# A change to a kernel

A Trainium2 kernel in raw Bass. Each change is traced through the code before it is run; then its result is given, and at the end why.

## The inputs

From the reference program:

~~~python
kernel_name = 'mk_decoder_postln_d1_seqx_r4_506d6e'
~~~

The reference program's inputs, by name, type and shape:

~~~text
x: float32 [32, 128, 256]
ctx_1024: float32 [32, 128, 256]
L0_attn_W_xproj: float32 [96, 256]
L0_attn_W_dt: float32 [256, 64]
L0_attn_b_dt: float32 [256]
L0_attn_A_log: float32 [256, 16]
L0_xattn_Wq: float32 [256, 256]
L0_xattn_Wk: float32 [256, 256]
L0_xattn_Wv: float32 [256, 256]
L0_xattn_Wo: float32 [256, 256]
L0_xattn_ln_gamma: float32 [256]
L0_xattn_ln_beta: float32 [256]
L0_ffn_Wg: float32 [256, 8]
L0_ffn_W1: float32 [8, 256, 1024]
L0_ffn_b1: float32 [8, 1024]
L0_ffn_W2: float32 [8, 1024, 256]
L0_ffn_b2: float32 [8, 256]
~~~

## The kernel

This version passes the check below. Parts that the changes do not touch are left out, as marked.

~~~python
from contextlib import ExitStack
import numpy as np
import concourse.bass as bass
from concourse import mybir
F32 = mybir.dt.float32
BF16 = mybir.dt.bfloat16
F32R = mybir.dt.float32r
I32 = mybir.dt.int32
ALU = mybir.AluOpType
ACT = mybir.ActivationFunctionType
AX = mybir.AxisListType
ds = bass.ds
P = 128
BATCH, SEQ, D = 32, 128, 256
T = BATCH * SEQ
KH = D // P
NT = T // P
NS, R = 16, 64
HEADS, DK = 16, 16
EXPERTS, FF = 8, 1024
TOPK = min(max(int(T * 2 / EXPERTS), 1), T)
EPS = 1e-5
ROW = D + EXPERTS
GB = 4
GT = GB * SEQ
# ... lines 26 to 31 stand in the diff
    dve.tensor_tensor(part[:, 0, :], even, odd, ALU.add)
    dve.tensor_tensor(part[:, 1, :], even, odd, ALU.subtract)
    dve.tensor_tensor(part[:, 2, :], stats[:, :, 2], stats[:, :, 5], ALU.add).then_inc(done, 1)
    dve.wait_ge(done, 3 * before + 1)
    dve.tensor_scalar(mean[:], part[:, 0, :], 0.5, None, ALU.mult)
    dve.scalar_tensor_tensor(part[:, 3, :], part[:, 1, :], 0.25, part[:, 1, :], ALU.mult, ALU.mult).then_inc(done, 1)
    dve.wait_ge(done, 3 * before + 2)
    dve.scalar_tensor_tensor(var[:], part[:, 2, :], 1.0 / D, part[:, 3, :], ALU.mult, ALU.add).then_inc(done, 1)
class Scope:
# ... lines 41 to 43 left out
    def sb(self, name, shape, dt=F32):
        return self.ctx.enter_context(self.nc.sbuf_tensor(f"{self.tag}_{name}", shape, dt))
    def ps(self, name, shape, dt=F32):
        return self.ctx.enter_context(self.nc.psum_tensor(f"{self.tag}_{name}_ps", shape, dt))
# ... lines 48 to 68 stand in the diff
        z_log = s.sb("z_log", [P, KH, GT])
# ... lines 70 to 77 stand in the diff
        stats = s.sb("stats", [P, GB, 6])
        moment = s.sb("moment", [P, GB, 2])
        scaled = s.sb("scaled", [P, GB])
        shift = s.sb("shift", [P, GB])
        zero = s.sb("zero", [P, GB])
# ... lines 83 to 90 stand in the diff
        proj_loaded = s.sem("proj_loaded")
        const_loaded = s.sem("const_loaded")
        x_loaded = [s.sem(f"x_loaded{i}") for i in range(2)]
        zeroed = s.sem("zeroed")
# ... lines 95 to 103 stand in the diff
        z_log_ready = s.sem("z_log_ready")
# ... lines 105 to 115 stand in the diff
        y_started = s.sem("y_started")
        y_copied = s.sem("y_copied")
# ... lines 118 to 121 left out
        scaled_ready = s.sem("scaled_ready")
        shift_ready = s.sem("shift_ready")
# ... lines 124 to 130 stand in the diff
                sp.dma_start(w_proj[:], w_proj_dram).then_inc(proj_loaded, 16)
                sp.dma_start(w_bc[:], w_bc_dram).then_inc(proj_loaded, 16)
                sp.dma_start(xT[0][:], xT_dram[:, :, 0:GT]).then_inc(x_loaded[0], 16)
# ... lines 134 to 149 stand in the diff
                    g = 2 * i + par
                    pe.wait_ge(x_loaded[par], 16 * (i + 1))
# ... lines 152 to 181 stand in the diff
                        last = pe.matmul(y_ps[k][:], ident[0][:], hc[:, n % RING, k, :], start=False, stop=(n == NS - 1))
                    last.then_inc(hc_summed, 1)
                def start_y(i, par):
# ... lines 185 to 188 left out
                    last.then_inc(y_started, 1)
                def turn(g):
# ... lines 191 to 193 left out
                    for j in range(GB):
                        for k in range(KH):
                            c = (j % 2) * D + k * P
                            last = pe.transpose(m_ps[j // 2][:, c:c + P], yT[:, k, j * P:(j + 1) * P], ident[0][:])
                    last.then_inc(turned, 1)
# ... lines 199 to 226 stand in the diff
                with pe.Fori(0, GROUPS // 2 - 1) as i:
                    group(i, 0)
# ... lines 229 to 236 stand in the diff
                    for k in range(KH):
                        c = (j % 2) * D + k * P
                        last = pe.transpose(m_ps[j // 2][:, c:c + P], yT[:, k, j * P:(j + 1) * P], ident[0][:])
                last.then_inc(turned, 1)
# ... lines 241 to 254 stand in the diff
                        act.wait_ge(z_log_ready, g)
                        act.wait_ge(delta_ready, g)
                    for k in range(KH):
                        act.activation(z_abs[:, k, :], m_ps[k][:], ACT.Abs, bias=b_dt[:, k:k + 1]).then_inc(z_abs_ready, 1)
                        act.activation(z_pos[:, k, :], m_ps[k][:], ACT.Relu, bias=b_dt[:, k:k + 1]).then_inc(z_pos_ready, 1)
# ... lines 260 to 262 left out
                def softplus_log(g, first=False):
                    act.wait_ge(z_exp_ready, g + 1)
# ... lines 265 to 277 stand in the diff
                def inv_std(g):
                    act.wait_ge(mv_ready, g + 1)
# ... lines 280 to 283 left out
                def normalise(g):
                    act.wait_ge(shift_ready, g + 1)
                    for j in range(GB):
                        last = act.activation(x1[:, ds(GB * g + j, 1), :].rearrange("p o d -> p (o d)"),
# ... lines 288 to 298 stand in the diff
                        q = STEPS * g + n
                        if n + 2 < STEPS:
                            decays(par, q + 2, n + 2)
                        elif not final:
# ... lines 303 to 334 stand in the diff
                softplus_exp(0)
                softplus_log(0, first=True)
                act.wait_ge(a_ready, 2)
                act.wait_ge(zeroed, 3)
# ... lines 339 to 344 stand in the diff
                group(GROUPS // 2 - 1, 0)
                group(GROUPS // 2 - 1, 1, final=True)
                copy_y(GROUPS)
                inv_std(GROUPS)
# ... lines 349 to 377 stand in the diff
                                               drive_ps[k][:], 0.0, ALU.mult, ALU.add).then_inc(scanned, 1)
                def statistics(g):
                    dve.wait_ge(turned, g + 2)
                    for j in range(GB):
                        last = dve.bn_stats(stats[:, j, :], m_ps[j // 2][:, (j % 2) * D:(j % 2 + 1) * D])
                    last.then_inc(stats_ready, 1)
                    dve.wait_ge(stats_ready, g + 1)
                    dve.wait_ge(shift_ready, g)
                    dve.sem_inc(stats_seen, 1)
# ... lines 387 to 417 stand in the diff
            @block.gpsimd
            def _(pool):
                def step_sizes(i, par, first=False):
                    g = 2 * i + par
                    pool.wait_ge(z_log_ready, g + 1)
                    pool.wait_ge(z_pos_ready, 2 * (g + 1))
# ... lines 424 to 441 stand in the diff
                                       c_sb[:, n % RING, :].unsqueeze(1).broadcast_to([P, KH, GT]), ALU.mult).then_inc(hc_ready, 1)
# ... lines 443 to 464 stand in the diff
                group(GROUPS // 2 - 1, 0)
                group(GROUPS // 2 - 1, 1, final=True)
                shifts(GROUPS)
# ... lines 468 to 472 left out
        last = pe.matmul(out, a_lo, b_hi, start=False, stop=stop and n == len(pairs) - 1, skip_group_check=True)
# ... lines 474 to 485 left out
def attention_phase(nc, x1, ident, gate_all, const, ctxT_dram, table_dram, acc_dram, choice, row, row_stored, finished):
    with ExitStack() as ctx:
        s = Scope(nc, ctx, "attn")
        (q_w_hi, q_w_lo), (kv_w_hi, kv_w_lo), (o_w_hi, o_w_lo) = const.w_parts
        w_g, norm, affine, pick, eps, ident_bf = const.w_g, const.norm, const.affine, const.pick, const.eps, const.ident_bf
# ... lines 491 to 493 left out
        ctxT = [s.sb(f"ctxT{i}", [P, KH, P]) for i in range(2)]
# ... lines 495 to 554 left out
        with nc.Block() as block:
            @block.sync
            def _(sp):
                def load_ctx(q):
                    since(sp, m["ctx_ready"], q.b - 1)
                    sp.dma_start(ctxT[q.parity][:], ctxT_dram[:, :, ds(q.b * SEQ, SEQ)]).then_inc(ctx_loaded[q.parity], 16)
                def store(q):
                    sp.wait_ge(m["gate_ready"], q.b + 1)
                    sp.dma_start(table_dram[ds(q.b * SEQ, SEQ), :], row[q.parity][:]).then_inc(row_stored[q.parity], 16)
                    sp.dma_start(acc_dram[ds(q.b * SEQ, SEQ), :], row[q.parity][:, 0:D]).then_inc(row_stored[q.parity], 16)
# ... lines 565 to 573 left out
            def _(pool):
                def copy_x1(q):
                    since(pool, m["x1_turned"], q.b - 1)
                    pool.tensor_copy(x1b[q.parity][:], x1[:, ds(GB + q.b, 1), :].rearrange("p o d -> p (o d)")).then_inc(m["x1b_ready"], 1)
                def split_ctx(q):
                    pool.wait_ge(ctx_loaded[q.parity], 16 * (q.half + 1))
                    since(pool, m["kv_ready"], q.b - 1)
                    pool.sem_inc(m["ctx_seen"], 1)
                    pool.tensor_copy(ctx_hi[q.parity][:], ctxT[q.parity][:]).then_inc(m["ctx_high"], 1)
                    pool.wait_ge(m["ctx_high"], q.b + 1)
                    pool.tensor_tensor(ctx_lo[q.parity][:], ctxT[q.parity][:], ctx_hi[q.parity][:].bitcast(F32), ALU.subtract).then_inc(m["ctx_ready"], 1)
                def halve_q(q):
                    pool.wait_ge(m["qk_ready"], q.b + 1)
                    since(pool, m["s_ready"], 4 * q.b)
                    pool.sem_inc(m["qb_seen"], 1)
# ... lines 589 to 591 left out
                def round_k(q):
                    since(pool, m["st_ready"], 4 * (q.b - 1))
                    pool.sem_inc(m["k_seen"], 1)
# ... lines 595 to 597 left out
                def rest_of_q(q):
                    pool.wait_ge(m["q_high"], q.b + 1)
                    pool.tensor_tensor(q_lo[q.parity][:], qT[q.parity][:], q_hi[q.parity][:].bitcast(F32), ALU.subtract).then_inc(m["qk_low"], 1)
                def rest_of_k(q):
                    pool.wait_ge(m["k_high"], q.b + 1)
                    pool.tensor_tensor(k_lo[q.parity][:], kT[q.parity][:], k_hi[q.parity][:].bitcast(F32), ALU.subtract).then_inc(m["qk_low"], 1)
                def normalise(q):
                    pool.wait_ge(m["o_rstd_ready"], q.b + 1)
                    since(pool, row_stored[q.parity], 32 * q.half)
                    pool.sem_inc(m["o_rstd_seen"], 1)
                    pool.tensor_scalar(row[q.parity][:, 0:D], res[:], o_mv[:, 0:1], o_rstd[:, 0:1], ALU.subtract,
                                       ALU.mult).then_inc(m["x2_ready"], 1)
                def round_mix(q):
                    pool.wait_ge(m["mix_ready"], q.b + 1)
                    since(pool, m["o_ready"], q.b)
                    pool.sem_inc(m["mix_seen"], 1)
                    pool.tensor_copy(mixT_hi[:], mixT[:]).then_inc(m["mixT_high"], 1)
                def rest_of_mix(q):
                    pool.wait_ge(m["mixT_high"], q.b + 1)
                    pool.tensor_tensor(mixT_lo[:], mixT[:], mixT_hi[:].bitcast(F32), ALU.subtract).then_inc(m["mixT_ready"], 1)
# ... lines 618 to 646 left out
            def _(pe):
# ... lines 648 to 674 left out
                def scores(q):
                    pe.wait_ge(m["qkb_ready"], 2 * (q.b + 1))
                    since(pe, m["exp_done"], 4 * q.b)
                    for k in range(KH):
                        for e in range(2):
                            c = (2 * k + e) * P
                            for j in range(4):
                                rows = slice(32 * j, 32 * j + 32)
# ... lines 683 to 690 left out
                def shifted_scores(q, k):
# ... lines 692 to 694 left out
                    for n, (kx, qx) in enumerate(((k_hi, q_hi), (k_hi, q_lo), (k_lo, q_hi))):
                        for j in range(4):
                            rows = slice(32 * j, 32 * j + 32)
# ... lines 698 to 700 left out
                def subtract_top(q):
                    pe.wait_ge(m["top_ready"], q.b + 1)
                    for k in range(KH):
                        for e in range(2):
                            c = (2 * k + e) * P
                            for j in range(4):
                                rows = slice(32 * j, 32 * j + 32)
# ... lines 708 to 934 left out
        self.w_g = s.sb("w_g", [P, KH, EXPERTS])
        self.norm = s.sb("norm", [P, 2, KH])
        self.even_odd = s.sb("even_odd", [P, 2])
        self.affine = s.sb("affine", [P, 2, 2, KH])
        self.pick = s.sb("pick", [P, HEADS, P], BF16)
# ... lines 940 to 967 left out
        self.before = s.sb("before", [P, P])
# ... lines 969 to 975 left out
class Weights:
    PIECES = 8
# ... lines 978 to 990 left out
    def piece(self, number, parity):
        first = number < self.PIECES
# ... lines 993 to 1033 left out
        bits_i, bits_f, same, before, place = const.bits_i, const.bits_f, const.same, const.before, const.place
# ... lines 1035 to 1249 left out
        self.part = self.number % 2
# ... lines 1251 to 1254 left out
def expert_phase(nc, ident, weights, inputs, lists_dram, table_dram, acc_dram, w1_dram, b1_dram, w2_dram, b2_dram):
    FT = FF // P
    ST = TOPK // P
    HS = ST // 2
    W = HS * P
    PIECES = weights.PIECES
    LAG = 2
    RING_H = 4
    with ExitStack() as ctx:
# ... lines 1264 to 1275 left out
        rows = [s.sb(f"rows{i}", [P, HS, D]) for i in range(2)]
# ... lines 1277 to 1293 left out
        rows_ready = s.sem("rows_ready")
        waited = inputs.waited
        PAIRS = EXPERTS // 2
        def halves(eng, half):
            half(Half(0, 0), before=False)
            for n in range(1, 4):
                half(Half(0, n))
            with eng.Fori(1, PAIRS - 1) as i:
                for n in range(4):
                    half(Half(i, n))
            for n in range(3):
                half(Half(PAIRS - 1, n))
            half(Half(PAIRS - 1, 3), after=False)
        def has_next_expert(h):
            return not (isinstance(h.pair, int) and h.pair == PAIRS - 1 and h.parity == 1)
        with nc.Block() as block:
            @block.sync
            def _(sp):
                def load(pair, par, first=False):
# ... lines 1313 to 1321 left out
                    if not first:
                        sp.wait_ge(rows_ready, ST * (e - 1))
                    sp.dma_start(b2[par][:], b2_dram[ds(e, 1)].broadcast_to([P, D])).then_inc(b2_loaded[par], 16)
# ... lines 1325 to 1332 left out
            def _(pool):
# ... lines 1334 to 1343 left out
                def scatter(h):
                    for t in range(HS):
                        pool.wait_ge(rows_ready, HS * h.u + t + 1)
# ... lines 1347 to 1349 left out
                        pool.sem_inc(waited, 1)
# ... lines 1351 to 1371 left out
            def _(pe):
# ... lines 1373 to 1378 left out
                def first(h, f):
# ... lines 1380 to 1418 left out
            def _(act):
# ... lines 1420 to 1426 left out
                def round_hidden(h, f):
                    act.wait_ge(gelu_done, FT * h.u + f + 1)
                    since(act, hid_used, FT * h.u + f + 1 - RING_H)
                    act.activation(hid_hi[:, f % RING_H, :], hid[:, f % 2, :], ACT.Copy).then_inc(hid_high, 1)
# ... lines 1431 to 1439 left out
            def _(dve):
                def rest_of_hidden(h, f):
                    dve.wait_ge(hid_high, FT * h.u + f + 1)
                    dve.tensor_tensor(hid_lo[:, f % RING_H, :], hid[:, f % 2, :], hid_hi[:, f % RING_H, :].bitcast(F32),
                                      ALU.subtract).then_inc(hid_ready, 1)
                def take_gates(h):
                    for part in range(2):
                        dve.wait_ge(gathered[h.parity][part], 16 * HS * (h.pair + 1))
                    dve.tensor_copy(gate[h.parity][:], xg[h.parity][:, :, ds(D + h.expert, 1)].rearrange("p s o -> p (s o)")).then_inc(gate_ready, 1)
                def split_rows(h, k):
# ... lines 1450 to 1452 left out
                    dve.tensor_tensor(x_lo[h.part][:, k, :], t_ps[k][:], x_hi[h.part][:, k, :].bitcast(F32), ALU.subtract).then_inc(x_ready, 1)
                def weigh(h):
# ... lines 1455 to 1457 left out
                    for b in range(2):
                        dve.tensor_tensor(rows[h.part][:, 2 * b:2 * b + 2, :], o_ps[2 * h.part + b][:].rearrange("p (t d) -> p t d", d=D),
                                          b2[h.parity][:].unsqueeze(1).broadcast_to([P, 2, D]), ALU.add).then_inc(biased, 1)
                    dve.wait_ge(gate_ready, h.expert + 1)
                    for t in range(HS):
# ... lines 1463 to 1465 left out
                        dve.tensor_scalar(rows[h.part][:, t, :], rows[h.part][:, t, :], gate[h.parity][:, n:n + 1], None,
                                          ALU.mult).then_inc(rows_ready, 1)
# ... lines 1468 to 1486 left out
def final_phase(nc, acc_dram, out_dram):
# ... lines 1488 to 1490 left out
    with ExitStack() as ctx:
# ... lines 1492 to 1510 left out
        def rows(dram, c):
            return dram[c * P * C:(c + 1) * P * C, :].rearrange("(p t) d -> p t d", t=C)
        with nc.Block() as block:
            @block.sync
            def _(sp):
                for c in range(CHUNKS):
                    sp.dma_start(a[:, c, :, :], rows(acc_dram, c)).then_inc(loaded[c], 16)
                for c in range(CHUNKS):
                    sp.wait_ge(normed_act, c + 1)
                    sp.wait_ge(normed_pool, c + 1)
                    sp.dma_start(rows(out_dram, c), o[:, c, :, :]).then_inc(stored, 16)
                sp.wait_ge(stored, 16 * CHUNKS)
            @block.vector
            def _(dve):
# ... lines 1525 to 1534 left out
                def shifts(c):
                    dve.wait_ge(rstd_ready, c + 1)
                    dve.scalar_tensor_tensor(shift[:, c, :], moment[:, c, :, 0], -1.0, rstd[:, c, :], ALU.mult, ALU.mult).then_inc(shift_ready, 1)
# ... lines 1538 to 1562 left out
            def _(pool):
                for c in range(CHUNKS):
                    pool.wait_ge(shift_ready, c + 1)
# ... lines 1566 to 1575 stand in the diff
        ident = s.sb("ident", [P, P])
        gate_all = s.sb("gate_all", [P, 2, EXPERTS, NT // 2])
        row = [s.sb(f"row{i}", [P, ROW]) for i in range(2)]
        row_stored = [s.sem(f"row_stored{i}") for i in range(2)]
        choice = ChoiceConstants(s, bits_i, bits_f, same, before, iota, place)
# ... lines 1581 to 1587 stand in the diff
            inputs = ExpertInput(Scope(nc, back, "input"))
            choose_phase(nc, ident, gate_all, row_stored, lists, table, choice, weights, inputs, w1, w2)
            expert_phase(nc, ident, weights, inputs, lists, table, acc, w1, b1, w2, b2)
        final_phase(nc, acc, out)
def kernel(x, ctx_1024, L0_attn_W_xproj, L0_attn_W_dt, L0_attn_b_dt, L0_attn_A_log, L0_xattn_Wq, L0_xattn_Wk,
           L0_xattn_Wv, L0_xattn_Wo, L0_xattn_ln_gamma, L0_xattn_ln_beta, L0_ffn_Wg, L0_ffn_W1, L0_ffn_b1,
           L0_ffn_W2, L0_ffn_b2):
    import ml_dtypes
    import concourse.bacc as bacc
    from concourse.bass_utils import run_bass_kernel_spmd
    def halves(a):
# ... lines 1599 to 1609 stand in the diff
    place = np.zeros((P, 1 + NT), np.float32)
    place[:, 0] = np.arange(P)
    for parity in range(2):
        place[:, 1 + parity * 16:1 + (parity + 1) * 16] = 2 * np.arange(16) + parity
    head_of = np.arange(P) // DK % 2
    even_odd = np.stack([head_of == 0, head_of == 1], axis=1).astype(np.float32)
    pick = np.zeros((P, HEADS, P), ml_dtypes.bfloat16)
    for h in range(HEADS):
        strip, k, e = h % 8 // 2, h // 8, h % 2
        pick[32 * strip + 2 * k + e, h, :] = -1
# ... lines 1620 to 1630 stand in the diff
        "w_kv": halves(np.concatenate([np.asarray(L0_xattn_Wk).T, np.asarray(L0_xattn_Wv).T], axis=1)),
        "w_o": halves(np.asarray(L0_xattn_Wo).T),
        "w_g": halves(np.asarray(L0_ffn_Wg)),
        "norm": np.ascontiguousarray(np.stack([np.asarray(a).reshape(KH, P) for a in (L0_xattn_ln_gamma, L0_xattn_ln_beta)]).transpose(2, 0, 1)),
        "even_odd": even_odd,
        "pick": pick,
        "bits_i": np.tile(bits, (P, 1, 1)),
        "bits_f": np.tile(bits[:-1, 0].astype(np.float32), (P, 1)),
        "same": same.astype(np.float32),
        "before": (same & (np.arange(P)[:, None] < np.arange(P)[None, :])).astype(np.float32),
        "iota": np.tile(np.arange(32, dtype=np.float32), (P, 1)),
# ... lines 1642 to 1653 left out
~~~

## The check

Each version is built for the chip and then run in the instruction-level simulator with its race detector on. The run must end, and the outputs must be finite and agree with the reference within bounds. A version can fail by a data race, a semaphore race, a deadlock, NaN or inf, wrong values, a read of memory that it has not written, or a refusal by the build. The simulator fills memory that was never written with NaN and refuses most reads of bytes that still belong to an earlier tile. The race detector takes semaphore waits and drains, with what follows from them, as order. Queue order serves between TensorE's matmuls and transposes, except in the row-tile case below; on another engine it does not order a compute instruction's write after an earlier compute instruction's read, whatever the distance. It also counts as data races, when nothing orders them, two engines on one PSUM bank and 32-partition quadrant, reads included; two matmuls from different row tiles of one tiling mode into one bank and quadrant; and two Pool instructions in which different Q7 cores both read or both write the same 16 partitions, the cores being counted from each operand's start partition. A wait on an engine's compute instruction covers its earlier compute instructions. Most reads of SBUF or PSUM bytes last written under another tensor's name are refused, padding included.

## Change 1, to the kernel above

~~~diff
--- before.py
+++ after.py
@@ -26,6 +26,8 @@
 GROUPS = T // GT
 RING = 4
 STEPS = NS
+LAG = 3
+POOL_STEPS = (2, 6, 9, 14)
 def merge_moments(dve, stats, stats_ready, stats_count, part, mean, var, done, before):
     even, odd = stats[:, :, 1], stats[:, :, 4]
     dve.wait_ge(stats_ready, stats_count)
@@ -48,21 +50,18 @@
     def sem(self, name):
         self.sems.append(self.ctx.enter_context(self.nc.semaphore(f"{self.tag}_{name}")))
         return self.sems[-1]
-def scan_phase(nc, x1, ident, xT_dram, w_proj_dram, w_bc_dram, w_dt_dram, b_dt_dram, a_log_dram, sel_dram, attention):
+def scan_phase(nc, x1, ident, xT_dram, w_proj_dram, w_bc_dram, w_dt_dram, b_dt_dram, a_log_dram, bc_dram, attention):
     with ExitStack() as ctx:
         s = Scope(nc, ctx, "scan")
         w_proj = s.sb("w_proj", [P, KH, R])
-        w_bc = s.sb("w_bc", [P, KH, 96])
+        w_bc = s.sb("w_bc", [P, KH, 2 * NS])
         w_dt = s.sb("w_dt", [R, D])
         b_dt = s.sb("b_dt", [P, KH])
         a_log = s.sb("a_log", [P, KH, NS])
         a_exp = s.sb("a_exp", [P, KH, NS])
         a_neg = s.sb("a_neg", [P, KH, NS])
-        sel = s.sb("sel", [96, 2 * NS, P], BF16)
         xT = [s.sb(f"xT{i}", [P, KH, GT]) for i in range(2)]
-        bcs = [s.sb(f"bcs{i}", [96, GT], BF16) for i in range(2)]
-        bc_rest = s.sb("bc_rest", [96, GT])
-        bc_mid = s.sb("bc_mid", [96, GT], BF16)
+        rows = s.sb("rows", [2 * NS, GT])
         dt_low = s.sb("dt_low", [R, GT])
         z_abs = s.sb("z_abs", [P, KH, GT])
         z_exp = s.sb("z_exp", [P, KH, GT])
@@ -70,8 +69,10 @@
         z_pos = s.sb("z_pos", [P, KH, GT])
         delta = [s.sb(f"delta{i}", [P, KH, GB, SEQ]) for i in range(2)]
         dx = [s.sb(f"dx{i}", [P, KH, GT]) for i in range(2)]
+        drive = s.sb("drive", [P, KH, GT])
         decay = s.sb("decay", [P, RING, KH, GB, SEQ])
         state = s.sb("state", [P, RING, KH, GT])
+        b_sb = s.sb("b_sb", [P, RING, GT])
         c_sb = s.sb("c_sb", [P, RING, GT])
         hc = s.sb("hc", [P, RING, KH, GT])
         yT = s.sb("yT", [P, KH, GT])
@@ -83,8 +84,7 @@
         ln_var = s.sb("ln_var", [P, GB])
         rstd = s.sb("rstd", [P, GB])
         eps = s.sb("eps", [P, 1])
-        b_ps = s.ps("b", [P, 512])
-        c_ps = s.ps("c", [P, 512])
+        dx_ps = [s.ps(f"dx{i}", [P, 512]) for i in range(KH)]
         drive_ps = [s.ps(f"drive{i}", [P, 512]) for i in range(KH)]
         y_ps = [s.ps(f"y{i}", [P, 512]) for i in range(KH)]
         m_ps = [s.ps(f"m{i}", [P, 512]) for i in range(2)]
@@ -95,9 +95,10 @@
         a_ready = s.sem("a_ready")
         proj_ready = s.sem("proj_ready")
         dt_copied = s.sem("dt_copied")
-        bc_high = s.sem("bc_high")
-        bc_step = s.sem("bc_step")
-        bcs_ready = s.sem("bcs_ready")
+        rows_ready = s.sem("rows_ready")
+        rows_stored = s.sem("rows_stored")
+        b_loaded = [s.sem(f"b_loaded{i}") for i in range(RING)]
+        c_loaded = [s.sem(f"c_loaded{i}") for i in range(RING)]
         z_ready = s.sem("z_ready")
         z_abs_ready = s.sem("z_abs_ready")
         z_exp_ready = s.sem("z_exp_ready")
@@ -105,11 +106,11 @@
         z_pos_ready = s.sem("z_pos_ready")
         delta_ready = s.sem("delta_ready")
         dx_ready = s.sem("dx_ready")
+        dx_copied = s.sem("dx_copied")
         decay_ready = s.sem("decay_ready")
-        b_ready = s.sem("b_ready")
-        c_ready = s.sem("c_ready")
-        c_copied = s.sem("c_copied")
         drive_ready = s.sem("drive_ready")
+        drive_made = s.sem("drive_made")
+        drive_copied = s.sem("drive_copied")
         scanned = s.sem("scanned")
         hc_ready = s.sem("hc_ready")
         hc_summed = s.sem("hc_summed")
@@ -124,7 +125,13 @@
         lv_ready = s.sem("lv_ready")
         rstd_ready = s.sem("rstd_ready")
         normed = s.sem("normed")
-        consts = 5
+        consts = 4
+        def pool_drives(g, n):
+            return len(POOL_STEPS) * g + len([x for x in POOL_STEPS if x <= n])
+        def dve_drives(g, n):
+            return KH * ((STEPS - len(POOL_STEPS)) * g + len([x for x in range(n + 1) if x not in POOL_STEPS]))
+        def slot_use(g, n):
+            return 16 * (STEPS // RING * g + n // RING + 1)
         with nc.Block() as block:
             @block.sync
             def _(sp):
@@ -134,16 +141,60 @@
                 sp.dma_start(w_dt[:], w_dt_dram).then_inc(const_loaded, 16)
                 sp.dma_start(b_dt[:], b_dt_dram).then_inc(const_loaded, 16)
                 sp.dma_start(a_log[:], a_log_dram).then_inc(const_loaded, 16)
-                sp.dma_start(sel[:], sel_dram).then_inc(const_loaded, 16)
                 sp.dma_start(ident[0][:], ident[1]).then_inc(const_loaded, 16)
+                def store_rows(i, par):
+                    g = 2 * i + par
+                    sp.wait_ge(rows_ready, g + 1)
+                    sp.dma_start(bc_dram[par], rows[:]).then_inc(rows_stored, 16)
+                def load_b(i, par, n, first=False):
+                    g = 2 * i + par
+                    if n == 0:
+                        sp.wait_ge(rows_stored, 16 * (g + 1))
+                    if not first:
+                        back, m = (g, n - RING) if n >= RING else (g - 1, n - RING + STEPS)
+                        if m in POOL_STEPS:
+                            sp.wait_ge(drive_made, pool_drives(back, m))
+                        else:
+                            sp.wait_ge(drive_ready, dve_drives(back, m))
+                    sp.dma_start(b_sb[:, n % RING, :], bc_dram[par, n:n + 1, :].broadcast_to([P, GT])).then_inc(b_loaded[n % RING], 16)
+                def load_c(i, par, n):
+                    g = 2 * i + par
+                    if n == 0:
+                        sp.wait_ge(rows_stored, 16 * (g + 1))
+                    sp.wait_ge(hc_ready, STEPS * g + n + 1)
+                    sp.dma_start(c_sb[:, n % RING, :], bc_dram[par, NS + n:NS + n + 1, :].broadcast_to([P, GT])
+                                 ).then_inc(c_loaded[n % RING], 16)
+                def group(i, par, fetch, final=False):
+                    g = 2 * i + par
+                    for n in range(STEPS):
+                        if n == STEPS - RING - 1 and not final:
+                            store_rows(i + par, 1 - par)
+                        ahead = n + RING
+                        if ahead < STEPS:
+                            load_b(i, par, ahead)
+                        elif not final:
+                            load_b(i + par, 1 - par, ahead - STEPS)
+                        ahead = n + RING - 1
+                        if ahead < STEPS:
+                            load_c(i, par, ahead)
+                        elif not final:
+                            load_c(i + par, 1 - par, ahead - STEPS)
+                        if n == STEPS - 2 and fetch:
+                            sp.wait_ge(y_started, g + 1)
+                            sp.wait_ge(dx_ready, g + 1)
+                            sp.dma_start(xT[par][:], xT_dram[:, :, ds((g + 2) * GT, GT)]).then_inc(x_loaded[par], 16)
+                store_rows(0, 0)
+                for n in range(RING):
+                    load_b(0, 0, n, first=True)
                 sp.dma_start(xT[1][:], xT_dram[:, :, GT:2 * GT]).then_inc(x_loaded[1], 16)
+                for n in range(RING - 1):
+                    load_c(0, 0, n)
                 attention.load(sp)
-                with sp.Fori(1, GROUPS // 2) as i:
-                    for par in range(2):
-                        g = 2 * i + par
-                        sp.wait_ge(y_started, g - 1)
-                        sp.wait_ge(dx_ready, g - 1)
-                        sp.dma_start(xT[par][:], xT_dram[:, :, ds(g * GT, GT)]).then_inc(x_loaded[par], 16)
+                with sp.Fori(0, GROUPS // 2 - 1) as i:
+                    group(i, 0, True)
+                    group(i, 1, True)
+                group(GROUPS // 2 - 1, 0, False)
+                group(GROUPS // 2 - 1, 1, False, final=True)
             @block.tensor
             def _(pe):
                 def project(i, par, first=False):
@@ -152,30 +203,16 @@
                     if not first:
                         pe.wait_ge(normed, g + 1)
                     for k in range(KH):
-                        pe.matmul(m_ps[0][0:R, :], w_proj[:, k, :], xT[par][:, k, :], start=(k == 0), stop=(k == KH - 1))
-                    for k in range(KH):
-                        last = pe.matmul(m_ps[1][0:96, :], w_bc[:, k, :], xT[par][:, k, :], start=(k == 0), stop=(k == KH - 1))
+                        pe.matmul(m_ps[1][0:2 * NS, :], w_bc[:, k, :], xT[par][:, k, :], start=(k == 0), stop=(k == KH - 1))
+                    for k in range(KH):
+                        last = pe.matmul(m_ps[0][0:R, :], w_proj[:, k, :], xT[par][:, k, :], start=(k == 0), stop=(k == KH - 1))
                     last.then_inc(proj_ready, 1)
-                def step_size(i, par):
-                    g = 2 * i + par
+                def step_size(g):
                     pe.wait_ge(dt_copied, g + 1)
-                    pe.wait_ge(bc_high, g + 1)
-                    pe.wait_ge(bc_step, 4 * g + 1)
+                    pe.wait_ge(rows_ready, g + 1)
                     for k in range(KH):
                         last = pe.matmul(m_ps[k][:], w_dt[:, k * P:(k + 1) * P], dt_low[:], start=True, stop=True)
                     last.then_inc(z_ready, 1)
-                def broadcast_b(i, par, n):
-                    g = 2 * i + par
-                    q = STEPS * g + n
-                    if n == 0:
-                        pe.wait_ge(bcs_ready, g + 1)
-                    pe.wait_ge(drive_ready, KH * q + 1)
-                    pe.matmul(b_ps[:], sel[:, n, :], bcs[par][:], start=True, stop=True).then_inc(b_ready, 1)
-                def broadcast_c(i, par, n):
-                    q = STEPS * (2 * i + par) + n
-                    pe.wait_ge(c_copied, q + 1)
-                    mm = pe.matmul(c_ps[:], sel[:, NS + n, :], bcs[par][:], start=True, stop=True)
-                    mm.then_inc(c_ready, 1)
                 def add_state(q, n):
                     pe.wait_ge(hc_ready, q + 1 + RING)
                     for k in range(KH):
@@ -199,28 +236,20 @@
                 def group(i, par, final=False):
                     g = 2 * i + par
                     for n in range(STEPS):
-                        ahead = (i, par, n + 1) if n + 1 < STEPS else None if final else (i + par, 1 - par, 0)
-                        if ahead:
-                            broadcast_b(*ahead)
-                        if n == 2:
+                        if n == LAG:
                             start_y(i, par)
-                        add_state(STEPS * g + n - 2, (n - 2) % STEPS)
-                        if ahead:
-                            broadcast_c(*ahead)
-                        if n == 3:
+                        add_state(STEPS * g + n - LAG, (n - LAG) % STEPS)
+                        if n == LAG + 1:
                             turn(g)
                         if not final:
                             if n == 7:
                                 project(i + par, 1 - par)
                             if n == 9:
-                                step_size(i + par, 1 - par)
-                pe.sem_inc(c_ready, 1)
+                                step_size(g + 1)
                 pe.wait_ge(proj_loaded, 16 * 2)
                 project(0, 0, first=True)
                 pe.wait_ge(const_loaded, 16 * consts)
-                step_size(0, 0)
-                broadcast_b(0, 0, 0)
-                broadcast_c(0, 0, 0)
+                step_size(0)
                 pe.wait_ge(zeroed, 3)
                 for k in range(KH):
                     pe.matmul(y_ps[k][:], ident[0][:], hc[:, RING - 1, k, :], start=True, stop=False)
@@ -229,8 +258,8 @@
                     group(i, 1)
                 group(GROUPS // 2 - 1, 0)
                 group(GROUPS // 2 - 1, 1, final=True)
-                add_state(STEPS * GROUPS - 2, NS - 2)
-                add_state(STEPS * GROUPS - 1, NS - 1)
+                for n in range(NS - LAG, NS):
+                    add_state(STEPS * (GROUPS - 1) + n, n)
                 turn_last = GROUPS
                 pe.wait_ge(y_copied, turn_last + 1)
                 for j in range(GB):
@@ -241,14 +270,13 @@
             @block.scalar
             def _(act):
                 nc.scalar.preload_act_table_set("natural_log_exp_and_others")
+                def copy_rows(g, first=False):
+                    act.wait_ge(proj_ready, g + 1)
+                    if not first:
+                        act.wait_ge(rows_stored, 16 * g)
+                    act.activation(rows[:], m_ps[1][0:2 * NS, :], ACT.Copy).then_inc(rows_ready, 1)
                 def copy_low(g):
-                    act.wait_ge(proj_ready, g + 1)
                     act.activation(dt_low[:], m_ps[0][0:R, :], ACT.Copy).then_inc(dt_copied, 1)
-                def high_part(i, par, first=False):
-                    g = 2 * i + par
-                    if not first:
-                        act.wait_ge(c_ready, STEPS * (g - 1) + 1)
-                    act.activation(bcs[par][:], m_ps[1][0:96, :], ACT.Copy).then_inc(bc_high, 1)
                 def softplus_parts(g, first=False):
                     act.wait_ge(z_ready, g + 1)
                     if not first:
@@ -265,13 +293,26 @@
                     if not first:
                         act.wait_ge(delta_ready, g)
                     act.activation(z_log[:], z_exp[:], ACT.Ln, bias=1.0).then_inc(z_log_ready, 1)
+                def copy_dx(i, par, first=False):
+                    g = 2 * i + par
+                    act.wait_ge(dx_ready, g + 1)
+                    if not first:
+                        act.wait_ge(drive_ready, dve_drives(g - 1, STEPS - 1))
+                    for k in range(KH):
+                        act.activation(dx_ps[k][:], dx[par][:, k, :], ACT.Copy).then_inc(dx_copied, 1)
                 def decays(par, q, n):
                     act.wait_ge(scanned, KH * (q + 1))
                     for k in range(KH):
                         act.activation(decay[:, n % RING, k, :, 1:SEQ], delta[par][:, k, :, 1:SEQ], ACT.Exp,
                                        scale=a_neg[:, k, n:n + 1]).then_inc(decay_ready, 1)
+                def copy_drive(g, n):
+                    q = STEPS * g + n
+                    act.wait_ge(drive_made, pool_drives(g, n))
+                    for k in range(KH):
+                        act.wait_ge(scanned, KH * (q + RING - 1) + k + 1)
+                        act.activation(drive_ps[k][:], drive[:, k, :], ACT.Copy).then_inc(drive_copied, 1)
                 def copy_y(g):
-                    act.wait_ge(hc_summed, STEPS * g + 4)
+                    act.wait_ge(hc_summed, STEPS * g + RING)
                     act.wait_ge(turned, g)
                     act.activation(yT[:, 0, :], y_ps[0][:], ACT.Copy)
                     act.activation(yT[:, 1, :], y_ps[1][:], ACT.Copy).then_inc(y_copied, 1)
@@ -288,11 +329,6 @@
                                               m_ps[j // 2][:, (j % 2) * D:(j % 2 + 1) * D], ACT.Identity,
                                               bias=shift[:, j:j + 1], scale=rstd[:, j:j + 1])
                     last.then_inc(normed, 1)
-                def middle_part(i, par):
-                    g = 2 * i + par
-                    act.wait_ge(bc_step, 4 * g + 1)
-                    act.activation(bcs[par][32:64, :], bc_rest[32:64, :], ACT.Copy).then_inc(bc_step, 1)
-                    act.activation(bc_mid[64:96, :], bc_rest[64:96, :], ACT.Copy).then_inc(bc_step, 1)
                 def group(i, par, final=False):
                     g = 2 * i + par
                     for n in range(STEPS):
@@ -303,32 +339,29 @@
                             if n + 2 == STEPS:
                                 act.wait_ge(delta_ready, g + 2)
                             decays(1 - par, q + 2, n + 2 - STEPS)
-                        act.wait_ge(c_ready, q + 2)
-                        act.wait_ge(hc_ready, q + 1)
-                        act.activation(c_sb[:, n % RING, :], c_ps[:], ACT.Copy).then_inc(c_copied, 1)
-                        if n == 2:
+                        if n + 1 in POOL_STEPS:
+                            copy_drive(g, n + 1)
+                        if n == LAG:
                             copy_y(g)
-                        if n == 5:
+                        if n == LAG + 3:
                             inv_std(g)
-                        if n == 7:
+                        if n == LAG + 4:
                             normalise(g)
                         if not final:
                             if n == 8:
+                                copy_rows(g + 1)
                                 copy_low(g + 1)
-                                high_part(i + par, 1 - par)
-                            if n == 9:
-                                middle_part(i + par, 1 - par)
                             if n == 10:
                                 softplus_parts(g + 1)
                                 softplus_exp(g + 1)
                             if n == 11:
                                 softplus_log(g + 1)
-                act.sem_inc(c_copied, 1)
+                            if n == 15:
+                                copy_dx(i + par, 1 - par)
                 act.sem_inc(turned, 1)
                 act.sem_inc(normed, 1)
+                copy_rows(0, first=True)
                 copy_low(0)
-                high_part(0, 0, first=True)
-                middle_part(0, 0)
                 act.wait_ge(const_loaded, 16 * consts)
                 act.activation(a_exp[:], a_log[:], ACT.Exp).then_inc(a_ready, 1)
                 softplus_parts(0, first=True)
@@ -339,6 +372,7 @@
                 act.wait_ge(delta_ready, 1)
                 for n in range(2):
                     decays(0, n, n)
+                copy_dx(0, 0, first=True)
                 with act.Fori(0, GROUPS // 2 - 1) as i:
                     group(i, 0)
                     group(i, 1)
@@ -349,29 +383,22 @@
                 normalise(GROUPS)
             @block.vector
             def _(dve):
-                def split(i, par):
-                    g = 2 * i + par
-                    dve.wait_ge(bc_high, g + 1)
-                    dve.tensor_tensor(bc_rest[:], m_ps[1][0:96, :], bcs[par][:], ALU.subtract).then_inc(bc_step, 1)
-                def last_part(i, par):
-                    g = 2 * i + par
-                    dve.wait_ge(bc_step, 4 * g + 3)
-                    dve.tensor_tensor(bcs[par][64:96, :], bc_rest[64:96, :], bc_mid[64:96, :], ALU.subtract).then_inc(bc_step, 1)
-                    dve.wait_ge(bc_step, 4 * g + 4)
-                    dve.sem_inc(bcs_ready, 1)
-                def drives(i, par, n):
-                    g = 2 * i + par
+                def drives(g, n):
                     q = STEPS * g + n
-                    if n == 0:
-                        dve.wait_ge(dx_ready, g + 1)
-                    dve.wait_ge(b_ready, q + 1)
-                    for k in range(KH):
+                    dve.wait_ge(b_loaded[n % RING], slot_use(g, n))
+                    for k in range(KH):
+                        if n == 0:
+                            dve.wait_ge(dx_copied, KH * g + k + 1)
                         dve.wait_ge(scanned, KH * (q + RING - 1) + k + 1)
-                        dve.tensor_tensor(drive_ps[k][:], dx[par][:, k, :], b_ps[:], ALU.mult).then_inc(drive_ready, 1)
-                def scan(q, n):
+                        dve.tensor_tensor(drive_ps[k][:], dx_ps[k][:], b_sb[:, n % RING, :], ALU.mult).then_inc(drive_ready, 1)
+                def scan(g, n):
+                    q = STEPS * g + n
                     dve.wait_ge(hc_ready, q + 1)
                     for k in range(KH):
-                        dve.wait_ge(drive_ready, KH * q + k + 2)
+                        if n in POOL_STEPS:
+                            dve.wait_ge(drive_copied, KH * pool_drives(g, n) + k + 1)
+                        else:
+                            dve.wait_ge(drive_ready, dve_drives(g, n) - KH + k + 1)
                         dve.wait_ge(decay_ready, KH * (q + 1) + k + 1)
                         dve.tensor_tensor_scan(state[:, n % RING, k, :],
                                                decay[:, n % RING, k, :, :].rearrange("p b t -> p (b t)"),
@@ -387,31 +414,23 @@
                     for j in range(GB):
                         last = dve.bn_aggr(moment[:, j, :], stats[:, j, :])
                     last.then_inc(mv_ready, 1)
-                def group(i, par, final=False):
-                    g = 2 * i + par
+                def group(g, final=False):
                     for n in range(STEPS):
-                        q = STEPS * g + n
-                        drives(i, par, n)
-                        scan(q, n)
-                        if n == 4:
+                        if n not in POOL_STEPS:
+                            drives(g, n)
+                        scan(g, n)
+                        if n == LAG + 2:
                             statistics(g)
-                        if n == 8 and not final:
-                            split(i + par, 1 - par)
-                        if n == 10 and not final:
-                            last_part(i + par, 1 - par)
-                dve.sem_inc(drive_ready, 1)
                 dve.sem_inc(scanned, KH * RING)
                 dve.memset(decay[:].rearrange("p r k b t -> p (r k b) t")[:, :, 0], 0.0).then_inc(zeroed, 1)
                 dve.memset(eps[:], EPS).then_inc(zeroed, 1)
-                split(0, 0)
                 dve.wait_ge(a_ready, 1)
                 dve.tensor_scalar(a_neg[:], a_exp[:], -1.0, None, ALU.mult).then_inc(a_ready, 1)
-                last_part(0, 0)
                 with dve.Fori(0, GROUPS // 2 - 1) as i:
-                    group(i, 0)
-                    group(i, 1)
-                group(GROUPS // 2 - 1, 0)
-                group(GROUPS // 2 - 1, 1, final=True)
+                    group(2 * i)
+                    group(2 * i + 1)
+                group(GROUPS - 2)
+                group(GROUPS - 1, final=True)
                 dve.wait_ge(const_loaded, 16 * consts)
                 attention.prepare(dve, ident[0])
                 statistics(GROUPS)
@@ -424,18 +443,28 @@
                     if not first:
                         pool.wait_ge(decay_ready, KH * STEPS * (g - 1) + KH)
                     pool.tensor_tensor(delta[par][:].rearrange("p k b t -> p k (b t)"), z_log[:], z_pos[:], ALU.add).then_inc(delta_ready, 1)
-                def step_inputs(i, par):
+                def step_inputs(i, par, first=False):
                     g = 2 * i + par
                     pool.wait_ge(delta_ready, g + 1)
+                    if not first:
+                        pool.wait_ge(dx_copied, KH * g)
                     pool.tensor_tensor(dx[par][:], delta[par][:].rearrange("p k b t -> p k (b t)"), xT[par][:], ALU.mult).then_inc(dx_ready, 1)
+                def make_drive(g, par, n):
+                    if n == POOL_STEPS[0]:
+                        pool.wait_ge(dx_ready, g + 1)
+                    pool.wait_ge(b_loaded[n % RING], slot_use(g, n))
+                    pool.wait_ge(drive_copied, KH * pool_drives(g, n))
+                    pool.tensor_tensor(drive[:], dx[par][:], b_sb[:, n % RING, :].unsqueeze(1).broadcast_to([P, KH, GT]),
+                                       ALU.mult).then_inc(drive_made, 1)
                 def shifts(g):
                     pool.wait_ge(rstd_ready, g + 1)
                     pool.tensor_tensor(scaled[:], moment[:, :, 0], rstd[:], ALU.mult).then_inc(scaled_ready, 1)
                     pool.wait_ge(scaled_ready, g + 1)
                     pool.wait_ge(normed, g + 1)
                     pool.tensor_tensor(shift[:], zero[:], scaled[:], ALU.subtract).then_inc(shift_ready, 1)
-                def outputs(q, n):
-                    pool.wait_ge(c_copied, q + 2)
+                def outputs(g, n):
+                    q = STEPS * g + n
+                    pool.wait_ge(c_loaded[n % RING], slot_use(g, n))
                     pool.wait_ge(scanned, KH * (q + 1 + RING))
                     pool.wait_ge(hc_summed, q + 1)
                     pool.tensor_tensor(hc[:, n % RING, :, :], state[:, n % RING, :, :],
@@ -443,22 +472,30 @@
                 def group(i, par, final=False):
                     g = 2 * i + par
                     for n in range(STEPS):
-                        outputs(STEPS * g + n, n)
-                        if n == 5:
+                        if n + 3 in POOL_STEPS:
+                            make_drive(g, par, n + 3)
+                        elif n + 3 - STEPS in POOL_STEPS and not final:
+                            make_drive(g + 1, 1 - par, n + 3 - STEPS)
+                        outputs(g, n)
+                        if n == LAG + 3:
                             shifts(g)
                         if not final:
                             if n == 11:
                                 step_sizes(i + par, 1 - par)
                             if n == 12:
                                 step_inputs(i + par, 1 - par)
-                pool.sem_inc(hc_summed, RING - 2)
+                pool.sem_inc(hc_summed, RING - LAG)
                 pool.sem_inc(decay_ready, 2)
+                pool.sem_inc(drive_copied, KH)
                 pool.memset(zero[:], 0.0)
-                pool.memset(hc[:, RING - 2:RING, :, :], 0.0).then_inc(zeroed, 1)
+                pool.memset(hc[:, RING - LAG:RING, :, :], 0.0).then_inc(zeroed, 1)
                 pool.wait_ge(zeroed, 3)
                 pool.sem_inc(hc_ready, RING)
                 step_sizes(0, 0, first=True)
-                step_inputs(0, 0)
+                step_inputs(0, 0, first=True)
+                for n in POOL_STEPS:
+                    if n < 3:
+                        make_drive(0, 0, n)
                 with pool.Fori(0, GROUPS // 2 - 1) as i:
                     group(i, 0)
                     group(i, 1)
@@ -1566,10 +1603,11 @@
                     for t in range(C - BY_POOL, C):
                         last = pool.tensor_scalar(o[:, c, t, :], a[:, c, t, :], rstd[:, c, t:t + 1], shift[:, c, t:t + 1], ALU.mult, ALU.add)
                     last.then_inc(normed_pool, 1)
-def build(nc, xT, w_proj, w_bc, w_dt, b_dt, a_log, sel, ident_dram, ctxT, w_q, w_kv, w_o, w_g, norm, even_odd, pick,
+def build(nc, xT, w_proj, w_bc, w_dt, b_dt, a_log, ident_dram, ctxT, w_q, w_kv, w_o, w_g, norm, even_odd, pick,
           bits_i, bits_f, same, before, iota, place, w1, b1, w2, b2, out):
     table = nc.dram_tensor("table", (T, ROW), F32, kind="Internal").ap()
     acc = nc.dram_tensor("acc", (T, D), F32, kind="Internal").ap()
+    rows = nc.dram_tensor("rows", (2, 2 * NS, GT), F32, kind="Internal").ap()
     lists = nc.dram_tensor("lists", (EXPERTS, TOPK), I32, kind="Internal").ap()
     with ExitStack() as ctx:
         s = Scope(nc, ctx, "all")
@@ -1581,7 +1619,7 @@
         with ExitStack() as front:
             x1 = Scope(nc, front, "front").sb("x1", [P, GB + NT, D])
             attention = AttentionConstants(Scope(nc, front, "xattn"), w_q, w_kv, w_o, w_g, norm, even_odd, pick)
-            scanned = scan_phase(nc, x1, (ident, ident_dram), xT, w_proj, w_bc, w_dt, b_dt, a_log, sel, attention)
+            scanned = scan_phase(nc, x1, (ident, ident_dram), xT, w_proj, w_bc, w_dt, b_dt, a_log, rows, attention)
             attention_phase(nc, x1, ident, gate_all, attention, ctxT, table, acc, choice, row, row_stored, scanned)
         with ExitStack() as back:
             weights = Weights(Scope(nc, back, "weights"))
@@ -1599,11 +1637,6 @@
         return np.ascontiguousarray(a.reshape(KH, P, -1).transpose(1, 0, 2))
     x = np.asarray(x)
     w_xproj = np.asarray(L0_attn_W_xproj)
-    w_bc = np.concatenate([w_xproj[R:]] * 3, axis=0)
-    sel = np.zeros((96, 2 * NS, P), ml_dtypes.bfloat16)
-    for part in range(3):
-        for n in range(2 * NS):
-            sel[32 * part + n, n, :] = 1
     bits = np.array([[n << shift for n in (1, 2, 3)] for shift in range(28, -1, -2)] + [[0, 0, 0]], np.int32)
     expert_of = np.arange(P) // (P // EXPERTS)
     same = expert_of[:, None] == expert_of[None, :]
@@ -1620,11 +1653,10 @@
     arrays = {
         "xT": halves(x.reshape(T, D).T),
         "w_proj": halves(w_xproj[:R].T),
-        "w_bc": halves(w_bc.T),
+        "w_bc": halves(w_xproj[R:].T),
         "w_dt": np.ascontiguousarray(np.asarray(L0_attn_W_dt).T),
         "b_dt": np.ascontiguousarray(np.asarray(L0_attn_b_dt).reshape(KH, P).T),
         "a_log": halves(np.asarray(L0_attn_A_log)),
-        "sel": sel,
         "ident": np.eye(P, dtype=np.float32),
         "ctxT": halves(np.asarray(ctx_1024).reshape(T, D).T),
         "w_q": halves(np.asarray(L0_xattn_Wq).T),
~~~

### Trace

1. Hunks in diff order.
   - Constants `LAG = 3` and `POOL_STEPS = (2, 6, 9, 14)`.
   - SBUF: `sel`, `bcs`, `bc_rest`, `bc_mid` go. `rows`, `drive`, `b_sb` come, and `w_bc` narrows to 32 columns.
   - PSUM: `b_ps`, `c_ps` become `dx_ps[0..1]`.
   - Semaphores: `rows_ready`, `rows_stored`, `b_loaded[4]`, `c_loaded[4]`, `dx_copied`, `drive_made`, `drive_copied`. `consts` is 4.
   - SP: row store to DRAM, broadcast loads, the `xT` prefetch moved.
   - PE: no broadcasts, and the hc sum lags by 3.
   - ACT: `copy_rows`, `copy_dx`, `copy_drive`.
   - DVE: drives read `dx_ps` and `b_sb`, and skip the Pool steps.
   - Pool: `make_drive`, new seeds.
   - Host: `sel` dropped, `w_bc` unreplicated, DRAM `rows` added.

2. Space and legality. PSUM holds dx 2, drive 2, y 2, m 2: eight banks. SBUF per partition loses 2048+2048+1024+8192+512 = 13824 bytes and gains 2048+4096+8192 = 14336, so it grows by 512. The DVE drive takes one PSUM input (`dx_ps`) and one SBUF input; the Trainium skill's PSUM page allows at most one from PSUM. Pool's `make_drive` touches SBUF only. The remaining constant loads are w_dt, b_dt, a_log, ident: four, matching `consts`.

3. Rows. PE writes `m_ps[1][0:32]`, then `m_ps[0][0:64]`, and the last matmul raises `proj_ready`. `copy_rows` waits on it, so `copy_low`, which lost its own wait, follows on the same queue. `step_size` overwrites both banks only after `dt_copied` and `rows_ready` reach g+1. `rows` is overwritten after `rows_stored >= 16*g`. `dt_low` is rewritten after ACT saw `z_ready` of the previous group.

4. DRAM rows. Can `store_rows(g+1)`, at SP n=11 of group g, overwrite `bc_dram[1-par]` while group g-1's loads still read it? By then `load_b(g,3)` has waited for the drive of (g-1,15), and `load_c(g,3)` for the hc of (g-1,15). Those consumers waited on `b_loaded[3]` and `c_loaded[3]`, and earlier ones precede them through like waits. The old reads are therefore finished. Reads of the new rows follow `rows_stored >= 16*(g+2)` in `load_b(g+1,0)`.

5. b slots. `slot_use(0,2)=16`, `slot_use(0,6)=32`, `slot_use(7,15)=512`. Reuse at n=6 waits `drive_made >= pool_drives(g,2)`; n=7 waits `dve_drives(g,3)`. For g=0 that is 2*3=6: drives 0, 1, 3, two increments each. At n=2 of the next group, m=14, a Pool step, and the Pool branch is taken. Reuse of a c slot waits `hc_ready >= q+1`; with the seed of 4 that means the hc of q-4 is done.

6. Drive counters. `drive_copied` is seeded 2 by Pool. For the c-th Pool drive, `make_drive` waits 2c, meaning c-1 earlier copies done, so `drive` is free. DVE waits 2c+k+1, exactly this copy's half k. ACT's increments follow `drive_made`, which follows the seed on Pool. `dve_drives(0,0)-2+k+1` is 1 then 2, matching `drive_ready` with its seed removed.

7. Drive banks. ACT writes `drive_ps[k]` after `scanned >= 2*(q+3)+k+1`; the seed of 8 makes that scan(q-1,k). DVE's next write waits for scan q. While ACT fills bank 1, DVE may scan bank 0: different banks. `dx_ps` is rewritten after `dve_drives(g-1,15)`, and its first readers wait `2g+k+1`.

8. dx reuse. `step_inputs(g')` writes the buffer last used by group g'-2. ACT's read is closed by `dx_copied >= 2*g'`. Pool's own reads in `make_drive(g'-2,14)` need more than queue order: `make_drive(g'-1,14)`, issued at n=11 before `step_inputs` at n=12, waits for every earlier `drive_copied`, hence for those reads. `delta` reuse is covered as well: `make_drive` at step 2 waited on `dx_ready` of the previous group.

9. The lag. hc slots 1..3 are zeroed. `add_state` with q=-3,-2,-1 reads slots 1, 2, 3. `hc_summed` starts at 1 and reaches 4 after those, which is `copy_y(0)`'s threshold. `outputs(q)` waits q+1, so the sum of q-4 is done. At the end n=13..15 are added: 1+3+128=132, and `copy_y(8)` needs 16*8+4=132.

10. Deadlock, start. SP stores rows 0 after PE and ACT, which need only loads already issued. `load_c(0..2)` needs `hc_ready` 1..3 from Pool's seed of 4, after `zeroed` 3. Pool's early `make_drive(0,0,2)` needs `b_loaded[2]` 16 and dx, both available.

11. Deadlock, middle group. ACT n=3 `copy_y` needs PE's add at n=2; PE `start_y` at n=3 then follows. Statistics come at DVE n=5, `inv_std` at ACT n=6, shifts at Pool n=6, normalise at ACT n=7, project at PE n=7. Pool's outputs(6) needs the sum of step 2, PE n=5. ACT n=8 `copy_drive(9)` needs scan 8, which needs hc 4, hence sum 0. Then `copy_rows` releases SP n=11, by which point b 14 and c 13 are already issued. Pool n=11 `make_drive(14)` needs b 14, which needs drive 10. ACT n=13 needs that drive, made before outputs(11).

12. Deadlock, turn of group. Pool n=15 makes drive 2 of g+1 before outputs(15). Its b load at SP n=14 needs `drive_made` of 14, and the preceding c loads need hc 12 and 13. All are earlier than Pool's block. `copy_dx` at ACT n=15 needs DVE's drive 15, whose b was loaded at SP n=11 and whose predecessor scan 14 has its copy from ACT n=13.

13. xT. The prefetch of g+2 waits `y_started` and `dx_ready` at g+1; loops 0..2 give loads 2..7. The reads by project, `start_y` and `step_inputs` of group g are covered. Lines of `start_y` and `turn` are partly left out, and the verdict does not lean on them.

14. Values. B and C now travel as fp32 without splitting; `halves(w_xproj[R:].T)` gives [128,2,32]. `LAG = 2` in the expert phase is local there.

15. Weighing. No step found an unordered pair, a miscount or a cycle. The riskiest new access is Pool's overwrite of `dx` after its own earlier reads, closed by `pool.wait_ge(drive_copied, KH * pool_drives(g, n))`. The forecast is a pass, with residual doubt about the left-out lines.

Verdict before the run: it passes the check (chance of passing: 83 in 100).

### Result

The version passed the check. It also gave the right result on a Trainium2 chip.

## Why change 1 passed

A near version deadlocked:

~~~text
DeadlockException: Deadlock detected!
simulate(): machine quiescent with 18 timeline(s) still parked — deadlock:
  Core 0: PE waits for ACT, ACT waits for PE.
  The program has branches, so an instruction said to be still to come may never run.
  Core 0: PE is stuck at I-613 (Matmult, kernel.py:225): scan_y_copied (Sem140) is 0 and must be >= 1. ACT I-1065 (Activation, kernel.py:318) would add 1, but comes 2 instructions after I-1063, where ACT is stuck; 4 more instructions would add to it.
  Core 0: ACT is stuck at I-1063 (EventSemaphore, just before kernel.py:317): scan_hc_summed (Sem138) is 4 and must be >= 5. PE I-599 (Matmult, kernel.py:219)
~~~

From that version to this one:

~~~diff
--- before.py
+++ after.py
@@ -313,5 +313,5 @@
                         act.activation(drive_ps[k][:], drive[:, k, :], ACT.Copy).then_inc(drive_copied, 1)
                 def copy_y(g):
-                    act.wait_ge(hc_summed, STEPS * g + 2 + LAG)
+                    act.wait_ge(hc_summed, STEPS * g + RING)
                     act.wait_ge(turned, g)
                     act.activation(yT[:, 0, :], y_ps[0][:], ACT.Copy)
~~~

The most fragile place is the handshake between PE and ACT over `y_ps`. `start_y(i, par)` stands at `n == LAG`, before that trip's `add_state`, and the message shows PE stuck there on `scan_y_copied`. ACT raises it only in `copy_y`, so `copy_y` may ask for no sum that PE issues after `start_y`.

Pool seeds `hc_summed` with `RING - LAG` = 1. Before `start_y` in group g, PE has added 3 + 16g times, so the count can reach 16g + 4 and no more. `act.wait_ge(hc_summed, STEPS * g + RING)` asks for exactly that. The seed and the lag cancel, so the threshold is `RING` whatever the lag.

The near version asked for `STEPS * g + 2 + LAG`, which is 5 in group 0. Its message reports `scan_hc_summed` "is 4 and must be >= 5" with ACT stuck, and `scan_y_copied` at 0 with PE stuck: the fifth increment lay behind PE's own wait. With `LAG` at 2 that formula would also give 4, the constant of the earlier kernel.

A smaller threshold would let `copy_y` read before the last sum (not run). The deciding rule, each queue waiting in its own order on the other, comes from the code and the message.

The trace in hindsight. Step 9 decided it: the seed of 1 plus three sums gives 4, `copy_y(0)`'s threshold, and 1+3+128=132 meets 16*8+4 at the end. Step 11 placed it: "`copy_y` needs PE's add at n=2; PE `start_y` at n=3 then follows".

Step 12 is false in "the preceding c loads need hc 12 and 13". Before `load_b(g+1,2)` at SP n=14, the last two c loads are c 15 and c 0 of g+1, which need hc 11 and 12. The load needing hc 13 follows it in the same trip. The conclusion stands, since all precede Pool's block at n=15.

The result settles step 13's doubt over the left-out lines of `start_y` and `turn`, as far as the check goes.

To carry over. When the lag of a pipelined accumulation changes, recount the semaphore's seed plus the increments issued before the producer's own wait, and check that the consumer's threshold covers the last sum it needs and does not exceed that count, rather than following the lag.
